# A change to a kernel

A Trainium2 kernel in raw Bass. Each change is traced through the code before it is run; then its result is given, and at the end why.

## The inputs

From the reference program:

~~~python
kernel_name = 'mk_adj_resnorm_d2_adj_r2_4a912c'
~~~

The reference program's inputs, by name, type and shape:

~~~text
x: float32 [5120, 64]
adj: float32 [5120, 5120]
L0_gnn_W_u: float32 [64, 64]
L0_gnn_diag_u: float32 [2048]
L0_gnn_par_u: float32 [2]
L0_gnn_W_i: float32 [64, 64]
L0_gnn_diag_i: float32 [3072]
L0_gnn_par_i: float32 [2]
L0_gnn_ln_gamma: float32 [64]
L0_gnn_ln_beta: float32 [64]
L1_gnn_t: float32 [1]
L1_gnn_B: float32 [64, 64]
L1_gnn_W1: float32 [65, 128]
L1_gnn_b1: float32 [128]
L1_gnn_W2: float32 [128, 64]
L1_gnn_b2: float32 [64]
~~~

## The kernel

This version passes the check below. Parts that the changes do not touch are left out, as marked.

~~~python
from contextlib import ExitStack
import concourse.bass as bass
from concourse import mybir
F32 = mybir.dt.float32
F32R = mybir.dt.float32r
ALU = mybir.AluOpType
ACT = mybir.ActivationFunctionType
AX = mybir.AxisListType
P = 128
D = 64
N = 5120
T = N // P
H = 128
USERS = 2048
LN_EPS = 1e-5
W = 256
NB = N // W
CH = W // P
G = 4
NG = T // G
RAW = 5
U = G // 2
NU = T // U
NAT = 5
DOUBLE = [NG - 1, NG - 2, 0]
P2_AFTER = {1: [0, 1], **{2 * g - 1: [g] for g in range(2, NG - 2)}, NU - 3: [NG - 2], NU - 1: [NG - 1]}
ADD_AFTER = {4: [0], 5: [1], **{2 * g + 3: [g] for g in range(2, NG - 2)}}
ADD_LATE_AFTER = {1: [NG - 2], 3: [NG - 1]}
ALONE = [NG - 2]
MAKE_Y_AFTER = 3
X_PARTS = [G, 3 * G, 6 * G, T]
ROUNDS = NG + 4
PIECES = 4
PW = N // PIECES
KP = PW // P
STAGE = 5
TB = 4
LAG = 3
FOLD = 832
SUM_AFTER = [1, 3, 6, 8]
EPI_AT = [4, 5, 6, *range(8, 20, 2), 36]
BANK_YT, BANK_Y = 0, 1
BANK_T = 2
BANK_P2 = 6
BANK_XST, BANK_E = 6, 7
BANK_H = 2
BANK_X1T, BANK_HID, BANK_Z, BANK_U = 4, 5, 0, 1
BANK_ACC = 6
BANK_OUT = 1
def build(nc, x, adj, W_u, diag_u, par_u, W_i, diag_i, par_i, ln_gamma, ln_beta, t, B, W1, b1, W2, b2, out):
    ctx = ExitStack()
    with ctx:
        def sb(name, shape, dt=F32, scope=ctx):
            return scope.enter_context(nc.sbuf_tensor(name, shape, dt))
        def sem(name):
            return ctx.enter_context(nc.semaphore(name))
        ps = ctx.enter_context(nc.psum_tensor("ps", [P, 8, 512], F32))
        ident = sb("ident", [P, P])
        ident_r = sb("ident_r", [P, P], F32R)
        X = sb("X", [P, T, D])
        stat = sb("stat", [P, T, 2 * D], F32R)
        hT = sb("hT", [P, N])
# ... lines 63 to 66 left out
        pp = sb("pp", [P, 2])
        gam = sb("gam", [P, D])
        bet = sb("bet", [P, D])
# ... lines 70 to 83 left out
        dump = hT[:, 0:G * (PW - FOLD)].rearrange("p (r c) -> p r c", r=G)
        accT = sb("accT", [P, G * P])
        with ExitStack() as first:
            AT = sb("AT", [P, NG + len(DOUBLE), 2, CH, G * P], F32R, first)
            raw = sb("raw", [P, RAW, G, W], scope=first)
            nat_hi = sb("nat_hi", [P, NAT, U, W], F32R, first)
            nat_lo = sb("nat_lo", [P, NAT, U, W], F32R, first)
            yT = sb("yT", [P, W], scope=first)
            ystat = sb("ystat", [P, CH, 2 * D], F32R, first)
        xs = hT[:, 0:2 * G * D].rearrange("p (s t d) -> p s t d", s=2, d=D)
        ef = hT[:, 2 * G * D:3 * G * D]
        xsT = hT[0:D, 3 * G * D:3 * G * D + G * P]
        SCRATCH = 3 * G * D + G * P
        with ExitStack() as second:
            raw2 = sb("raw2", [P, PIECES, G, PW], scope=second)
            s_hi = sb("s_hi", [P, STAGE, G * P], F32R, second)
            s_lo = sb("s_lo", [P, STAGE, G * P], F32R, second)
            Z = sb("Z", [P, T, D], scope=second)
            R = sb("R", [P, T, D], scope=second)
# ... lines 103 to 117 left out
        x_in = [sem(f"x_in{i}") for i in range(len(X_PARTS))]
        diag_turned, diag_made, B_turned, BT_made = sem("diag_turned"), sem("diag_made"), sem("B_turned"), sem("BT_made")
        raw_in = [sem(f"raw_in{s}") for s in range(RAW)]
        id_zero, id_made, id_round = sem("id_zero"), sem("id_made"), sem("id_round")
        pp_made, hb_made = sem("pp_made"), sem("hb_made")
        xs_made, xs_turned, xsT_copied, e_mm, e_made = (sem(n) for n in ("xs_made", "xs_turned", "xsT_copied", "e_mm", "e_made"))
        e_sum, e_hi = sem("e_sum"), sem("e_hi")
        x_doubled, base_made = sem("x_doubled"), sem("base_made")
        hT_zeroed, scratch_zeroed = sem("hT_zeroed"), sem("scratch_zeroed")
        hi_ready = sem("hi_ready")
        lo_dve, lo_pool = sem("lo_dve"), sem("lo_pool")
        t_done, at_ready = sem("t_done"), sem("at_ready")
        p1_done, yT_copied, y_turned = sem("p1_done"), sem("yT_copied"), sem("y_turned")
        y_hi, y_ready = sem("y_hi"), sem("y_ready")
        p2_done, h_added = sem("p2_done"), sem("h_added")
        add_made, centre_made, eps_set = sem("add_made"), sem("centre_made"), sem("eps_set")
        h_centred, sq1_made, sq1_summed, rstd1_ready, h_scaled = (
# ... lines 135 to 150 left out
        UT = USERS // P
        E_CONSTS, CONSTS = 7, 8
        RSTD_SCALE = float(D) ** 0.5
        EPI = len(EPI_AT)
        def slot_of(J, g):
            if g in DOUBLE:
                return g + (NG + DOUBLE.index(g) - g) * (J % 2)
            return g
        def acc(m):
            if isinstance(m, int):
                return ps[:, BANK_ACC + m % 2, :]
            return ps[:, bass.ds(m % 2 + BANK_ACC, 1), :].rearrange("p a c -> p (a c)")
        block = ctx.enter_context(nc.Block())
        @block.sync
        def _(sp):
            def load_x(i):
                tiles = slice(X_PARTS[i - 1] if i else 0, X_PARTS[i])
                sp.dma_start(X[:, tiles, :], x_v[:, tiles, :]).then_inc(x_in[i], 16)
            def load_consts():
                with nc.allow_non_contiguous_dma("small constants, once"):
                    for dst, src in (
                        (gam[:, :], ln_gamma.partition_broadcast(P)),
                        (b2r[:, :], b2.partition_broadcast(P)),
                        (Bs[:, :], B),
                        (w1[:, :], W1[0:D, :]),
                        (w1t[:, :], W1[D:D + 1, :].rearrange("a h -> h a")),
                        (b1c[:, :], b1.rearrange("(h a) -> h a", a=1)),
                        (tc[:, :], t.partition_broadcast(P)),
                        (w2[:, :], W2),
                    ):
                        sp.dma_start(dst, src).then_inc(consts_in, 16)
            def load_block(J, peeled):
                first_col = J * W if peeled else sp.snap(J * W)
                for g in range(NG):
                    if peeled and 1 <= g < len(X_PARTS):
                        load_x(g)
                    if peeled and g == RAW:
                        load_consts()
                    s = g % RAW
                    if not peeled or g >= RAW:
                        done = G // U * (NG * J + g - RAW + 1)
                        sp.wait_ge(lo_dve, done)
                        sp.wait_ge(lo_pool, done)
                    sp.dma_start(raw[:, s, :, :], adj_cols[:, g, :, bass.ds(first_col, W)]).then_inc(raw_in[s], 16)
            load_x(0)
            with nc.allow_non_contiguous_dma("small constants, once"):
                sp.dma_start(wu[:, :], W_u).then_inc(e_consts_in, 16)
                sp.dma_start(wi[:, :], W_i).then_inc(e_consts_in, 16)
                sp.dma_start(pars[:, 0:2], par_u.partition_broadcast(P)).then_inc(e_consts_in, 16)
            load_block(0, True)
            with sp.Fori(1, NB) as J:
                load_block(J, False)
            def load_piece(m, c):
                sp.dma_start(raw2[:, c, :, :], adj_cols[:, m, :, c * PW:(c + 1) * PW]).then_inc(raw2_in[c], 16)
            def store(m):
                first_tile = sp.snap(m * G) if not isinstance(m, int) else m * G
                sp.wait_ge(epi_link, EPI * (m + 1))
                sp.dma_start(out_v[:, bass.ds(first_tile, G), :], R[:, bass.ds(first_tile, G), :]).then_inc(stored, 16)
            for c in range(PIECES):
                last = -(-(c + 1) * G * PW // (2 * CH * G * P)) - 1
                sp.wait_ge(p2_done, NG * (NB - 1) + last + 1)
                load_piece(0, c)
            def load_group(m):
                for c in range(PIECES):
                    n = PIECES * (m - 1) + c
                    sp.wait_ge(turned, n + 1)
                    sp.wait_ge(fold1, n + 1)
                    sp.wait_ge(act_summed, n + 1)
                    load_piece(m, c)
            load_group(1)
# ... lines 221 to 224 left out
            store(NG - 1)
            sp.wait_ge(stored, 16 * NG)
        @block.scalar
        def _(act):
            with nc.allow_non_contiguous_dma("small constants, once"):
# ... lines 230 to 234 left out
                ):
                    act.dma_start(dst, src).then_inc(e_consts_in, 16)
            def copy_xsT(g):
                act.wait_ge(xs_turned, g + 1)
                if g:
                    act.wait_ge(e_mm, g)
                act.copy(xsT, ps[0:D, BANK_XST, :]).then_inc(xsT_copied, 1)
            def copy_yT(J):
                act.wait_ge(p1_done, NU * J)
                act.copy(yT[:, :], ps[:, BANK_YT, 0:W]).then_inc(yT_copied, 1)
            def keep_tiles(J, peeled):
                for g in range(NG):
                    for half in range(2):
                        if peeled and half and g + 2 < NG:
                            copy_xsT(g + 2)
                        u = 2 * (NG * J + g) + half
                        act.wait_ge(t_done, u + 1)
                        if not peeled and half == 0 and g not in DOUBLE:
                            act.wait_ge(p2_done, NG * (J - 1) + g + 1)
                        b0 = BANK_T + 2 * half
                        dst = AT[:, slot_of(J, g), :, :, half * 2 * P:(half + 1) * 2 * P]
                        act.copy(dst.rearrange("p h k (r i) -> p r (h k) i", r=2),
                                 ps[:, b0:b0 + 2, :].rearrange("p r (q i) -> p r q i", i=P)).then_inc(at_ready, 1)
            copy_xsT(0)
            copy_xsT(1)
            keep_tiles(0, True)
# ... lines 261 to 264 left out
            for i in range(ROUNDS):
                if 3 <= i < NG + 3:
                    g = i - 3
                    act.wait_ge(x1_turned, g + 1)
                    if g >= 1:
                        act.wait_ge(hid_mm, g)
                    act.copy(xT[:, :], ps[0:D, BANK_X1T, :]).then_inc(xT_copied, 1)
                if i < NG:
                    act.wait_ge(h_centred, i + 1)
# ... lines 274 to 298 left out
            def copy_acc(m):
                act.wait_ge(p3_done, T * m)
                act.copy(accT[:, :], acc(m - 1)).then_inc(acc_copied, 1)
            def split_hi(m, peeled):
                for k in range(T):
                    v = T * m + k
                    act.wait_ge(t2_done, v + 1)
                    if not peeled or k >= STAGE:
                        act.wait_ge(p3_done, v - STAGE + 1)
                    act.copy(s_hi[:, k % STAGE, :], ps[:, BANK_T + k % TB, :]).then_inc(hi2_ready, 1)
                    if k == LAG and not peeled:
                        copy_acc(m)
                    if k % KP in SUM_AFTER:
                        c, r = k // KP, SUM_AFTER.index(k % KP)
                        if r == 0:
                            act.wait_ge(raw2_in[c], 16 * (m + 1))
                            if not peeled or c:
                                act.wait_ge(act_summed, PIECES * m + c)
                        ins = act.activation(dump[:, r, :], raw2[:, c, r, FOLD:PW], ACT.Copy,
                                             accum_out=rsp[:, bass.ds(m * G + r, 1), PIECES + c])
# ... lines 319 to 325 left out
        def _(pool):
            pool.memset(ident[:, :], 0.0).then_inc(id_zero, 1)
            pool.wait_ge(id_zero, 1)
            pool.affine_select(out=ident[:, :], in_=ident[:, :], compare_op=ALU.not_equal, fill=1.0, base=0,
                               pattern=[[-1, P]], channel_multiplier=1).then_inc(id_made, 1)
            pool.wait_ge(id_made, 1)
            pool.tensor_tensor(add_halves[:, :], ident[:, 0:D], ident[:, D:2 * D], ALU.add).then_inc(add_made, 1)
            pool.memset(minus_half[:, :], -0.5).then_inc(half_made, 1)
            pool.memset(hT[:, SCRATCH:N], 0.0).then_inc(hT_zeroed, 1)
            def split_lo(J, u):
                half = u % 2
                pool.wait_ge(hi_ready, NU * J + u + 1)
                pool.tensor_tensor(nat_lo[:, u % NAT, 1, :], raw[:, u // 2 % RAW, half * U + 1, :],
                                   nat_hi[:, u % NAT, 1, :].bitcast(F32), ALU.subtract).then_inc(lo_pool, 1)
            for u in range(NU):
                split_lo(0, u)
                if u % 2:
                    g = u // 2
                    xg = X[:, g * G:(g + 1) * G, :]
                    pool.wait_ge(e_made, g + 1)
                    pool.tensor_tensor(xg, xg, xg, ALU.add).then_inc(x_doubled, 1)
                    pool.wait_ge(x_doubled, g + 1)
                    pool.tensor_tensor(xg, xg, bet[:, :].unsqueeze(1).to_broadcast([P, G, D]), ALU.add).then_inc(base_made, 1)
            with pool.Fori(1, NB) as J:
                for u in range(NU):
                    split_lo(J, u)
            pool.wait_ge(p1_done, NB * NU)
            pool.wait_ge(base_made, NG)
            pool.wait_ge(half_made, 1)
            pool.memset(sq[:, :, :, :], LN_EPS * D).then_inc(eps_set, 1)
            pool.memset(osq[:, :, D], LN_EPS * D).then_inc(eps_set, 1)
            def rstd_of(ln, ready):
                pool.tensor_tensor(rstd[:, ln, :], sqsum[:, ln, :], minus_half[:, :], ALU.pow).then_inc(ready, 1)
            for i in range(NG + 2):
                if i >= 2:
                    g = i - 2
                    pool.wait_ge(x1_ready, g + 1)
                    pool.tensor_tensor(R[:, g * G:(g + 1) * G, :], x1[:, g % 2, :, :],
                                       b2r[:, :].unsqueeze(1).to_broadcast([P, G, D]), ALU.add).then_inc(x1b_made, 1)
                if i < NG:
                    pool.wait_ge(sq1_summed, i + 1)
# ... lines 367 to 370 left out
            def rstd_of_out(m):
                pool.wait_ge(epi_link, EPI * m + EPI - 1)
                pool.tensor_tensor(ost[:, 2, :], ost[:, 1, :], minus_half[:, 0:G], ALU.pow).then_inc(orstd_ready, 1)
            def fold(m, peeled):
                for c in range(PIECES):
                    if not peeled and c == 2:
# ... lines 377 to 380 left out
                    if not peeled or c:
                        pool.wait_ge(fold_summed, n)
                    pool.tensor_tensor(f1[:, :, :], raw2[:, c, :, 0:q], raw2[:, c, :, q:2 * q], ALU.add).then_inc(fold1, 1)
                    pool.wait_ge(fold1, n + 1)
                    q //= 2
                    pool.tensor_tensor(f1[:, :, 0:q], f1[:, :, 0:q], f1[:, :, q:2 * q], ALU.add).then_inc(fold2, 1)
                    pool.wait_ge(fold2, n + 1)
                    q //= 2
                    pool.tensor_tensor(f1[:, :, 0:q], f1[:, :, 0:q], f1[:, :, q:2 * q], ALU.add).then_inc(fold3, 1)
            fold(0, True)
            with pool.Fori(1, NG) as m:
                fold(m, False)
            rstd_of_out(NG - 1)
        @block.vector
        def _(dve):
            dve.wait_ge(id_made, 1)
            dve.tensor_copy(ident_r[:, :], ident[:, :]).then_inc(id_round, 1)
            dve.wait_ge(e_consts_in, 16 * E_CONSTS)
            dve.tensor_tensor(pp[:, :], pars[:, 0:4:2], pars[:, 1:4:2], ALU.mult).then_inc(pp_made, 1)
            dve.wait_ge(diag_turned, 1)
            dve.tensor_copy(diag[:, :], ps[:, BANK_E, 0:T]).then_inc(diag_made, 1)
            dve.wait_ge(diag_made, 1)
            def scale_x(g):
                if g * G in [0] + X_PARTS:
                    dve.wait_ge(x_in[([0] + X_PARTS).index(g * G)], 16)
                if g >= 2:
                    dve.wait_ge(xs_turned, g - 1)
                dve.tensor_tensor(xs[:, g % 2, :, :], X[:, g * G:(g + 1) * G, :],
                                  diag[:, g * G:(g + 1) * G].unsqueeze(2).to_broadcast([P, G, D]),
                                  ALU.mult).then_inc(xs_made, 1)
            def make_e(g):
                who = 0 if g * G < UT else 1
                dve.wait_ge(e_mm, g + 1)
                if g == 0:
                    dve.wait_ge(pp_made, 1)
                else:
                    dve.wait_ge(e_made, g)
                dve.scalar_tensor_tensor(ef, ps[:, BANK_E, 0:G * D], pp[:, who:who + 1],
                                         X[:, g * G:(g + 1) * G, :].rearrange("p t d -> p (t d)"),
                                         ALU.mult, ALU.add).then_inc(e_sum, 1)
                dve.wait_ge(e_sum, g + 1)
                dst = stat[:, g * G:(g + 1) * G, :]
                ev = ef.rearrange("p (t d) -> p t d", d=D)
                dve.tensor_copy(dst[:, :, 0:D], ev).then_inc(e_hi, 1)
                dve.wait_ge(e_hi, g + 1)
                dve.tensor_tensor(dst[:, :, D:2 * D], ev, dst[:, :, 0:D].bitcast(F32), ALU.subtract).then_inc(e_made, 1)
            scale_x(0)
            scale_x(1)
            def split(J, u, peeled):
                n = NU * J + u
                g, half = u // 2, u % 2
                s = g % RAW
                if half == 0:
                    dve.wait_ge(raw_in[s], 16 * (NG // RAW * J + g // RAW + 1))
                if not peeled or u >= NAT:
                    dve.wait_ge(p1_done, n - NAT + 1)
                dve.tensor_copy(nat_hi[:, u % NAT, :, :], raw[:, s, half * U:(half + 1) * U, :]).then_inc(hi_ready, 1)
                dve.wait_ge(hi_ready, n + 1)
                dve.tensor_tensor(nat_lo[:, u % NAT, 0, :], raw[:, s, half * U, :], nat_hi[:, u % NAT, 0, :].bitcast(F32),
                                  ALU.subtract).then_inc(lo_dve, 1)
            def make_y(J):
                dve.wait_ge(y_turned, J)
                yv = ps[:, BANK_Y, 0:CH * D].rearrange("p (k d) -> p k d", d=D)
                dve.tensor_copy(ystat[:, :, 0:D], yv).then_inc(y_hi, 1)
                dve.wait_ge(y_hi, J)
                dve.tensor_tensor(ystat[:, :, D:2 * D], yv, ystat[:, :, 0:D].bitcast(F32), ALU.subtract).then_inc(y_ready, 1)
            def add_h(J, g):
                dve.wait_ge(p2_done, NG * (J - 1) + g + 1)
                cols = hT[:, g * G * P:(g + 1) * G * P]
                dve.tensor_tensor(cols, cols, ps[:, BANK_P2 + g % 2, :], ALU.add).then_inc(h_added, 1)
            def make_consts():
                dve.wait_ge(consts_in, 16 * CONSTS)
                dve.scalar_tensor_tensor(hbias[:, :], w1t[:, :], tc[:, 0:1], b1c[:, :], ALU.mult, ALU.add).then_inc(hb_made, 1)
                dve.wait_ge(add_made, 1)
                dve.tensor_scalar(centre[:, 0, :], add_halves[:, :], -1.0 / D, None, ALU.add).then_inc(centre_made, 1)
                dve.wait_ge(centre_made, 1)
                dve.tensor_tensor(centre[:, 1, :], centre[:, 0, :], gam[:, :], ALU.mult).then_inc(centre_made, 1)
            split(0, 0, True)
            split(0, 1, True)
            make_e(0)
            scale_x(2)
            split(0, 2, True)
            split(0, 3, True)
            for g in range(NG - 1):
                make_e(g + 1)
                if g == NG // 2:
# ... lines 467 to 469 left out
                if g + 2 == NG:
                    dve.wait_ge(e_made, NG)
                    dve.memset(hT[:, 0:SCRATCH], 0.0).then_inc(scratch_zeroed, 1)
                for u in (2 * g + 4, 2 * g + 5):
                    if u < NU:
                        split(0, u, True)
            dve.wait_ge(B_turned, 1)
            dve.tensor_copy(BTs[:, :], ps[0:D, BANK_E, 0:D]).then_inc(BT_made, 1)
            dve.wait_ge(hT_zeroed, 1)
            dve.wait_ge(scratch_zeroed, 1)
            def block_work(J, first):
                for u in range(NU):
                    split(J, u, False)
                    if not first:
                        for g in ADD_LATE_AFTER.get(u, []):
                            add_h(J - 1, g)
                    if u == MAKE_Y_AFTER:
                        make_y(J)
                    for g in ADD_AFTER.get(u, []):
                        add_h(J, g)
            block_work(1, True)
            with dve.Fori(2, NB) as J:
                block_work(J, False)
            for late in ADD_LATE_AFTER.values():
                for g in late:
                    add_h(NB - 1, g)
            make_y(NB)
            def inner_sum(dst, src):
                return dve.tensor_reduce(dst, src, AX.X, ALU.add)
            wide = [P, G, D]
            add_h(NB, 0)
            for i in range(ROUNDS):
                if 1 <= i < NG + 1:
# ... lines 503 to 508 left out
                    dve.scalar_tensor_tensor(ag, hv[:, :, 1, :], RSTD_SCALE,
                                             rstd[:, 0, :].unsqueeze(2).to_broadcast(wide),
                                             ALU.mult, ALU.mult).then_inc(h_scaled, 1)
                    dve.wait_ge(h_scaled, g + 1)
                    dve.tensor_tensor(ag, ag, X[:, g * G:(g + 1) * G, :], ALU.add).then_inc(a_ready, 1)
                if i >= 4:
                    g = i - 4
                    tiles = slice(g * G, (g + 1) * G)
                    dve.wait_ge(z_copied, g + 1)
                    dve.tensor_tensor(stat[:, tiles, D:2 * D], ps[:, BANK_Z, 0:G * D].rearrange("p (t d) -> p t d", d=D),
                                      stat[:, tiles, 0:D].bitcast(F32), ALU.subtract).then_inc(z_ready, 1)
                if 1 <= i < NG + 1:
                    dve.wait_ge(a_ready, i)
# ... lines 522 to 580 left out
            def split_lo(m, peeled):
                for k in range(T):
                    v = T * m + k
                    dve.wait_ge(hi2_ready, v + 1)
                    dve.tensor_tensor(s_lo[:, k % STAGE, :], ps[:, BANK_T + k % TB, :],
                                      s_hi[:, k % STAGE, :].bitcast(F32), ALU.subtract).then_inc(lo2_ready, 1)
                    if not peeled and k in EPI_AT:
                        epilogue(m - 1, EPI_AT.index(k))
                    if k % KP == KP - 1:
                        c = k // KP
                        dve.wait_ge(fold3, PIECES * m + c + 1)
                        inner_sum(rsp[:, bass.ds(m * G, G), c], f1[:, :, 0:FOLD // 8]).then_inc(fold_summed, 1)
            split_lo(0, True)
# ... lines 594 to 598 left out
        def _(pe):
            pe.wait_ge(id_made, 1)
            pe.wait_ge(e_consts_in, 16 * E_CONSTS)
            pe.transpose(ps[:, BANK_E, 0:T], diag_rows[:, :], ident[0:T, 0:T]).then_inc(diag_turned, 1)
            def turn_xs(g):
                pe.wait_ge(xs_made, g + 1)
                if g:
                    pe.wait_ge(xsT_copied, g)
                for r in range(G):
                    ins = pe.transpose(ps[0:D, BANK_XST, r * P:(r + 1) * P], xs[:, g % 2, r, :], ident[:, :])
                ins.then_inc(xs_turned, 1)
            def mm_e(g):
                pe.wait_ge(xsT_copied, g + 1)
                if g:
                    pe.wait_ge(e_sum, g)
                else:
                    pe.wait_ge(diag_made, 1)
                w = wu if g * G < UT else wi
                for r in range(G):
                    ins = pe.matmul(ps[:, BANK_E, r * D:(r + 1) * D], xsT[:, r * P:(r + 1) * P], w[:, :],
                                    start=True, stop=True)
                ins.then_inc(e_mm, 1)
            turn_xs(0)
            mm_e(0)
            turn_xs(1)
            def turn_tiles(J, u, peeled):
                n = NU * J + u
                pe.wait_ge(lo_dve, n + 1)
                pe.wait_ge(lo_pool, n + 1)
                if not peeled or u >= 2:
                    pe.wait_ge(at_ready, n - 1)
                for r in range(U):
                    for h, part in enumerate((nat_hi, nat_lo)):
                        for k in range(CH):
                            q = h * CH + k
                            ins = pe.transpose(ps[:, BANK_T + u % 2 * U + r, q * P:(q + 1) * P].bitcast(F32R),
                                               part[:, u % NAT, r, k * P:(k + 1) * P], ident_r[:, :])
                ins.then_inc(t_done, 1)
            def mm_y(u):
                for r in range(U):
                    i = u * U + r
                    for part in (nat_hi, nat_lo):
                        ins = pe.matmul(ps[:, BANK_YT, 0:W], stat[:, i, :], part[:, u % NAT, r, :],
                                        start=(i == 0 and part is nat_hi), stop=(i == T - 1 and part is nat_lo))
                ins.then_inc(p1_done, 1)
            def turn_y(J):
                pe.wait_ge(yT_copied, J)
                for k in range(CH):
                    ins = pe.matmul(ps[:, BANK_Y, k * D:(k + 1) * D], yT[:, k * P:(k + 1) * P], add_halves[:, :],
                                    start=True, stop=True)
                ins.then_inc(y_turned, 1)
            def mm_h(J, g):
                if g == 0:
                    pe.wait_ge(y_ready, J)
                pe.wait_ge(at_ready, 2 * (NG * (J - 1) + g + 1))
                if g >= 2:
                    pe.wait_ge(h_added, NG * (J - 1) + g - 1)
                for k in range(CH):
                    for h in range(2):
                        ins = pe.matmul(ps[:, BANK_P2 + g % 2, :], ystat[:, k, :], AT[:, slot_of(J - 1, g), h, k, :],
                                        start=(k == 0 and h == 0), stop=(k == CH - 1 and h == 1))
                ins.then_inc(p2_done, 1)
            def block_products(J):
                for u in range(NU):
                    if u // 2 in ALONE:
                        turn_tiles(J, u, False)
                    elif u % 2 == 0:
                        turn_tiles(J, u, False)
                        if u == 0:
                            turn_y(J)
                        turn_tiles(J, u + 1, False)
                    mm_y(u)
                    for g in P2_AFTER.get(u, []):
                        mm_h(J, g)
            pe.wait_ge(id_round, 1)
            for g in range(NG):
                if g == 0:
                    turn_tiles(0, 0, True)
                if g + 1 < NG:
                    mm_e(g + 1)
                if g:
                    turn_tiles(0, 2 * g, True)
                pe.wait_ge(e_made, g + 1)
                mm_y(2 * g)
                if g + 2 < NG:
                    turn_xs(g + 2)
                elif g + 1 == NG:
                    pe.wait_ge(consts_in, 16 * CONSTS)
                    pe.transpose(ps[0:D, BANK_E, 0:D], Bs[:, :], ident[0:D, 0:D]).then_inc(B_turned, 1)
                turn_tiles(0, 2 * g + 1, True)
                mm_y(2 * g + 1)
            pe.wait_ge(centre_made, 2)
            pe.wait_ge(BT_made, 1)
            with pe.Fori(1, NB) as J:
                block_products(J)
            turn_y(NB)
            def centre_h(g):
                pe.wait_ge(h_added, NG * (NB - 1) + g + 1)
                if g >= 2:
                    pe.wait_ge(h_scaled, g - 1)
                elif g == 0:
                    pe.wait_ge(at_ready, NB * NU)
                for r in range(G):
                    i = g * G + r
                    ins = pe.matmul(ps[:, BANK_H + g % 2, r * P:(r + 1) * P], hT[:, i * P:(i + 1) * P],
                                    centre[:, :, :].rearrange("p w d -> p (w d)"), start=True, stop=True)
                ins.then_inc(h_centred, 1)
            def turn_x1(g):
                pe.wait_ge(x1_ready, g + 1)
                if g:
                    pe.wait_ge(xT_copied, g)
                for r in range(G):
                    ins = pe.transpose(ps[0:D, BANK_X1T, r * P:(r + 1) * P], x1[:, g % 2, r, :], ident[:, :])
                ins.then_inc(x1_turned, 1)
            def mm_z(g):
                pe.wait_ge(xT_copied, g + 1)
                if g:
                    pe.wait_ge(z_copied, g)
                    pe.wait_ge(z_ready, g)
                for r in range(G):
                    ins = pe.matmul(ps[:, BANK_Z, r * D:(r + 1) * D], xT[:, r * P:(r + 1) * P], BTs[:, :],
                                    start=True, stop=True)
                ins.then_inc(z_mm, 1)
                if g:
                    pe.wait_ge(hid_made, g)
                pe.matmul(ps[:, BANK_HID, :], w1[:, :], xT[:, :], start=True, stop=True).then_inc(hid_mm, 1)
            def mm_u(g):
                pe.wait_ge(hid_made, g + 1)
                if g:
                    pe.wait_ge(r_ready, g)
                for r in range(G):
                    ins = pe.matmul(ps[:, BANK_U, r * D:(r + 1) * D], hid[:, r * P:(r + 1) * P], w2[:, :],
                                    start=True, stop=True)
                ins.then_inc(u_mm, 1)
# ... lines 733 to 745 left out
            def turn_chunk(m, k, peeled):
                v = T * m + k
                if k % KP == 0:
                    pe.wait_ge(raw2_in[k // KP], 16 * (m + 1))
                if not peeled or k >= TB:
                    pe.wait_ge(lo2_ready, v - TB + 1)
                for r in range(G):
                    ins = pe.transpose(ps[:, BANK_T + k % TB, r * P:(r + 1) * P],
                                       raw2[:, k // KP, r, (k % KP) * P:(k % KP + 1) * P], ident[:, :])
                ins.then_inc(t2_done, 1)
            def mm_az(m, k):
                pe.wait_ge(lo2_ready, T * m + k + 1)
                ins = pe.matmul(acc(m), stat[:, k, :], s_hi[:, k % STAGE, :], start=(k == 0), stop=False)
                if k % KP == KP - 1:
                    ins.then_inc(turned, 1)
                pe.matmul(acc(m), stat[:, k, :], s_lo[:, k % STAGE, :], start=False,
                          stop=(k == T - 1)).then_inc(p3_done, 1)
            def turn_out(m):
                pe.wait_ge(acc_copied, m)
                for r in range(G):
                    ins = pe.transpose(ps[:, BANK_OUT, r * P:(r + 1) * P], accT[:, r * P:(r + 1) * P], ident[:, :])
                ins.then_inc(o_turned, 1)
            def row_group(m, peeled):
                for k in range(T):
                    turn_chunk(m, k, peeled)
                    if k >= LAG:
                        mm_az(m, k - LAG)
                    elif not peeled:
                        mm_az(m - 1, T - LAG + k)
                    if k == LAG + 2 and not peeled:
                        turn_out(m)
# ... lines 777 to 786 left out
_INS = ["x", "adj", "L0_gnn_W_u", "L0_gnn_diag_u", "L0_gnn_par_u", "L0_gnn_W_i", "L0_gnn_diag_i", "L0_gnn_par_i",
        "L0_gnn_ln_gamma", "L0_gnn_ln_beta", "L1_gnn_t", "L1_gnn_B", "L1_gnn_W1", "L1_gnn_b1", "L1_gnn_W2", "L1_gnn_b2"]
def kernel(**inputs):
# ... lines 790 to 795 left out
    for name in _INS:
        a = _np.ascontiguousarray(inputs[name])
        arrays[f"in_{name}_dram"] = a
        args.append(nc.dram_tensor(f"in_{name}_dram", a.shape, _mybir.dt.from_np(a.dtype), kind="ExternalInput").ap())
    args.append(nc.dram_tensor("out_0_dram", (N, D), F32, kind="ExternalOutput").ap())
# ... lines 801 to 804 left out
~~~

## The check

Each version is built for the chip and then run in the instruction-level simulator with its race detector on. The run must end, and the outputs must be finite and agree with the reference within bounds. A version can fail by a data race, a semaphore race, a deadlock, NaN or inf, wrong values, a read of memory that it has not written, or a refusal by the build. The simulator fills memory that was never written with NaN and refuses most reads of bytes that still belong to an earlier tile.

## Change 1, to the kernel above

~~~diff
--- before.py
+++ after.py
@@ -18,16 +18,9 @@
 CH = W // P
 G = 4
 NG = T // G
-RAW = 5
-U = G // 2
-NU = T // U
-NAT = 5
-DOUBLE = [NG - 1, NG - 2, 0]
-P2_AFTER = {1: [0, 1], **{2 * g - 1: [g] for g in range(2, NG - 2)}, NU - 3: [NG - 2], NU - 1: [NG - 1]}
-ADD_AFTER = {4: [0], 5: [1], **{2 * g + 3: [g] for g in range(2, NG - 2)}}
-ADD_LATE_AFTER = {1: [NG - 2], 3: [NG - 1]}
-ALONE = [NG - 2]
-MAKE_Y_AFTER = 3
+RAW = NG
+DOUBLE = [0]
+HN = G * P // 2
 X_PARTS = [G, 3 * G, 6 * G, T]
 ROUNDS = NG + 4
 PIECES = 4
@@ -56,7 +49,6 @@
             return ctx.enter_context(nc.semaphore(name))
         ps = ctx.enter_context(nc.psum_tensor("ps", [P, 8, 512], F32))
         ident = sb("ident", [P, P])
-        ident_r = sb("ident_r", [P, P], F32R)
         X = sb("X", [P, T, D])
         stat = sb("stat", [P, T, 2 * D], F32R)
         hT = sb("hT", [P, N])
@@ -84,16 +76,14 @@
         dump = hT[:, 0:G * (PW - FOLD)].rearrange("p (r c) -> p r c", r=G)
         accT = sb("accT", [P, G * P])
         with ExitStack() as first:
-            AT = sb("AT", [P, NG + len(DOUBLE), 2, CH, G * P], F32R, first)
+            AT = sb("AT", [P, NG + len(DOUBLE), CH, G * P], scope=first)
             raw = sb("raw", [P, RAW, G, W], scope=first)
-            nat_hi = sb("nat_hi", [P, NAT, U, W], F32R, first)
-            nat_lo = sb("nat_lo", [P, NAT, U, W], F32R, first)
+            E = sb("E", [P, T, D], scope=first)
             yT = sb("yT", [P, W], scope=first)
-            ystat = sb("ystat", [P, CH, 2 * D], F32R, first)
+            y = sb("y", [P, CH, D], scope=first)
         xs = hT[:, 0:2 * G * D].rearrange("p (s t d) -> p s t d", s=2, d=D)
-        ef = hT[:, 2 * G * D:3 * G * D]
-        xsT = hT[0:D, 3 * G * D:3 * G * D + G * P]
-        SCRATCH = 3 * G * D + G * P
+        xsT = hT[0:D, 2 * G * D:2 * G * D + G * P]
+        SCRATCH = 2 * G * D + G * P
         with ExitStack() as second:
             raw2 = sb("raw2", [P, PIECES, G, PW], scope=second)
             s_hi = sb("s_hi", [P, STAGE, G * P], F32R, second)
@@ -118,17 +108,14 @@
         x_in = [sem(f"x_in{i}") for i in range(len(X_PARTS))]
         diag_turned, diag_made, B_turned, BT_made = sem("diag_turned"), sem("diag_made"), sem("B_turned"), sem("BT_made")
         raw_in = [sem(f"raw_in{s}") for s in range(RAW)]
-        id_zero, id_made, id_round = sem("id_zero"), sem("id_made"), sem("id_round")
+        id_zero, id_made = sem("id_zero"), sem("id_made")
         pp_made, hb_made = sem("pp_made"), sem("hb_made")
         xs_made, xs_turned, xsT_copied, e_mm, e_made = (sem(n) for n in ("xs_made", "xs_turned", "xsT_copied", "e_mm", "e_made"))
-        e_sum, e_hi = sem("e_sum"), sem("e_hi")
         x_doubled, base_made = sem("x_doubled"), sem("base_made")
         hT_zeroed, scratch_zeroed = sem("hT_zeroed"), sem("scratch_zeroed")
-        hi_ready = sem("hi_ready")
-        lo_dve, lo_pool = sem("lo_dve"), sem("lo_pool")
         t_done, at_ready = sem("t_done"), sem("at_ready")
         p1_done, yT_copied, y_turned = sem("p1_done"), sem("yT_copied"), sem("y_turned")
-        y_hi, y_ready = sem("y_hi"), sem("y_ready")
+        y_ready = sem("y_ready")
         p2_done, h_added = sem("p2_done"), sem("h_added")
         add_made, centre_made, eps_set = sem("add_made"), sem("centre_made"), sem("eps_set")
         h_centred, sq1_made, sq1_summed, rstd1_ready, h_scaled = (
@@ -184,13 +171,11 @@
                 for g in range(NG):
                     if peeled and 1 <= g < len(X_PARTS):
                         load_x(g)
-                    if peeled and g == RAW:
+                    if peeled and g == NG // 2:
                         load_consts()
                     s = g % RAW
-                    if not peeled or g >= RAW:
-                        done = G // U * (NG * J + g - RAW + 1)
-                        sp.wait_ge(lo_dve, done)
-                        sp.wait_ge(lo_pool, done)
+                    if not peeled:
+                        sp.wait_ge(p1_done, 2 * (NG * (J - 1) + g + 1))
                     sp.dma_start(raw[:, s, :, :], adj_cols[:, g, :, bass.ds(first_col, W)]).then_inc(raw_in[s], 16)
             load_x(0)
             with nc.allow_non_contiguous_dma("small constants, once"):
@@ -208,7 +193,7 @@
                 sp.dma_start(out_v[:, bass.ds(first_tile, G), :], R[:, bass.ds(first_tile, G), :]).then_inc(stored, 16)
             for c in range(PIECES):
                 last = -(-(c + 1) * G * PW // (2 * CH * G * P)) - 1
-                sp.wait_ge(p2_done, NG * (NB - 1) + last + 1)
+                sp.wait_ge(p2_done, 2 * (NG * (NB - 1) + last + 1))
                 load_piece(0, c)
             def load_group(m):
                 for c in range(PIECES):
@@ -240,21 +225,18 @@
                     act.wait_ge(e_mm, g)
                 act.copy(xsT, ps[0:D, BANK_XST, :]).then_inc(xsT_copied, 1)
             def copy_yT(J):
-                act.wait_ge(p1_done, NU * J)
+                act.wait_ge(p1_done, 2 * NG * J)
                 act.copy(yT[:, :], ps[:, BANK_YT, 0:W]).then_inc(yT_copied, 1)
             def keep_tiles(J, peeled):
                 for g in range(NG):
-                    for half in range(2):
-                        if peeled and half and g + 2 < NG:
-                            copy_xsT(g + 2)
-                        u = 2 * (NG * J + g) + half
-                        act.wait_ge(t_done, u + 1)
-                        if not peeled and half == 0 and g not in DOUBLE:
-                            act.wait_ge(p2_done, NG * (J - 1) + g + 1)
-                        b0 = BANK_T + 2 * half
-                        dst = AT[:, slot_of(J, g), :, :, half * 2 * P:(half + 1) * 2 * P]
-                        act.copy(dst.rearrange("p h k (r i) -> p r (h k) i", r=2),
-                                 ps[:, b0:b0 + 2, :].rearrange("p r (q i) -> p r q i", i=P)).then_inc(at_ready, 1)
+                    if peeled and g + 2 < NG:
+                        copy_xsT(g + 2)
+                    n = NG * J + g
+                    act.wait_ge(t_done, n + 1)
+                    if not peeled and g not in DOUBLE:
+                        act.wait_ge(p2_done, 2 * (NG * (J - 1) + g + 1))
+                    b0 = BANK_T + g % 2 * CH
+                    act.copy(AT[:, slot_of(J, g), :, :], ps[:, b0:b0 + CH, :]).then_inc(at_ready, 1)
             copy_xsT(0)
             copy_xsT(1)
             keep_tiles(0, True)
@@ -332,24 +314,13 @@
             pool.tensor_tensor(add_halves[:, :], ident[:, 0:D], ident[:, D:2 * D], ALU.add).then_inc(add_made, 1)
             pool.memset(minus_half[:, :], -0.5).then_inc(half_made, 1)
             pool.memset(hT[:, SCRATCH:N], 0.0).then_inc(hT_zeroed, 1)
-            def split_lo(J, u):
-                half = u % 2
-                pool.wait_ge(hi_ready, NU * J + u + 1)
-                pool.tensor_tensor(nat_lo[:, u % NAT, 1, :], raw[:, u // 2 % RAW, half * U + 1, :],
-                                   nat_hi[:, u % NAT, 1, :].bitcast(F32), ALU.subtract).then_inc(lo_pool, 1)
-            for u in range(NU):
-                split_lo(0, u)
-                if u % 2:
-                    g = u // 2
-                    xg = X[:, g * G:(g + 1) * G, :]
-                    pool.wait_ge(e_made, g + 1)
-                    pool.tensor_tensor(xg, xg, xg, ALU.add).then_inc(x_doubled, 1)
-                    pool.wait_ge(x_doubled, g + 1)
-                    pool.tensor_tensor(xg, xg, bet[:, :].unsqueeze(1).to_broadcast([P, G, D]), ALU.add).then_inc(base_made, 1)
-            with pool.Fori(1, NB) as J:
-                for u in range(NU):
-                    split_lo(J, u)
-            pool.wait_ge(p1_done, NB * NU)
+            for g in range(NG):
+                xg = X[:, g * G:(g + 1) * G, :]
+                pool.wait_ge(e_made, g + 1)
+                pool.tensor_tensor(xg, xg, xg, ALU.add).then_inc(x_doubled, 1)
+                pool.wait_ge(x_doubled, g + 1)
+                pool.tensor_tensor(xg, xg, bet[:, :].unsqueeze(1).to_broadcast([P, G, D]), ALU.add).then_inc(base_made, 1)
+            pool.wait_ge(p1_done, 2 * NB * NG)
             pool.wait_ge(base_made, NG)
             pool.wait_ge(half_made, 1)
             pool.memset(sq[:, :, :, :], LN_EPS * D).then_inc(eps_set, 1)
@@ -394,7 +365,6 @@
         @block.vector
         def _(dve):
             dve.wait_ge(id_made, 1)
-            dve.tensor_copy(ident_r[:, :], ident[:, :]).then_inc(id_round, 1)
             dve.wait_ge(e_consts_in, 16 * E_CONSTS)
             dve.tensor_tensor(pp[:, :], pars[:, 0:4:2], pars[:, 1:4:2], ALU.mult).then_inc(pp_made, 1)
             dve.wait_ge(diag_turned, 1)
@@ -413,39 +383,17 @@
                 dve.wait_ge(e_mm, g + 1)
                 if g == 0:
                     dve.wait_ge(pp_made, 1)
-                else:
-                    dve.wait_ge(e_made, g)
-                dve.scalar_tensor_tensor(ef, ps[:, BANK_E, 0:G * D], pp[:, who:who + 1],
-                                         X[:, g * G:(g + 1) * G, :].rearrange("p t d -> p (t d)"),
-                                         ALU.mult, ALU.add).then_inc(e_sum, 1)
-                dve.wait_ge(e_sum, g + 1)
-                dst = stat[:, g * G:(g + 1) * G, :]
-                ev = ef.rearrange("p (t d) -> p t d", d=D)
-                dve.tensor_copy(dst[:, :, 0:D], ev).then_inc(e_hi, 1)
-                dve.wait_ge(e_hi, g + 1)
-                dve.tensor_tensor(dst[:, :, D:2 * D], ev, dst[:, :, 0:D].bitcast(F32), ALU.subtract).then_inc(e_made, 1)
+                dve.scalar_tensor_tensor(E[:, g * G:(g + 1) * G, :].rearrange("p t d -> p (t d)"), ps[:, BANK_E, 0:G * D],
+                                         pp[:, who:who + 1], X[:, g * G:(g + 1) * G, :].rearrange("p t d -> p (t d)"),
+                                         ALU.mult, ALU.add).then_inc(e_made, 1)
             scale_x(0)
             scale_x(1)
-            def split(J, u, peeled):
-                n = NU * J + u
-                g, half = u // 2, u % 2
-                s = g % RAW
-                if half == 0:
-                    dve.wait_ge(raw_in[s], 16 * (NG // RAW * J + g // RAW + 1))
-                if not peeled or u >= NAT:
-                    dve.wait_ge(p1_done, n - NAT + 1)
-                dve.tensor_copy(nat_hi[:, u % NAT, :, :], raw[:, s, half * U:(half + 1) * U, :]).then_inc(hi_ready, 1)
-                dve.wait_ge(hi_ready, n + 1)
-                dve.tensor_tensor(nat_lo[:, u % NAT, 0, :], raw[:, s, half * U, :], nat_hi[:, u % NAT, 0, :].bitcast(F32),
-                                  ALU.subtract).then_inc(lo_dve, 1)
             def make_y(J):
                 dve.wait_ge(y_turned, J)
                 yv = ps[:, BANK_Y, 0:CH * D].rearrange("p (k d) -> p k d", d=D)
-                dve.tensor_copy(ystat[:, :, 0:D], yv).then_inc(y_hi, 1)
-                dve.wait_ge(y_hi, J)
-                dve.tensor_tensor(ystat[:, :, D:2 * D], yv, ystat[:, :, 0:D].bitcast(F32), ALU.subtract).then_inc(y_ready, 1)
+                dve.tensor_copy(y[:, :, :], yv).then_inc(y_ready, 1)
             def add_h(J, g):
-                dve.wait_ge(p2_done, NG * (J - 1) + g + 1)
+                dve.wait_ge(p2_done, 2 * (NG * (J - 1) + g + 1))
                 cols = hT[:, g * G * P:(g + 1) * G * P]
                 dve.tensor_tensor(cols, cols, ps[:, BANK_P2 + g % 2, :], ALU.add).then_inc(h_added, 1)
             def make_consts():
@@ -455,12 +403,8 @@
                 dve.tensor_scalar(centre[:, 0, :], add_halves[:, :], -1.0 / D, None, ALU.add).then_inc(centre_made, 1)
                 dve.wait_ge(centre_made, 1)
                 dve.tensor_tensor(centre[:, 1, :], centre[:, 0, :], gam[:, :], ALU.mult).then_inc(centre_made, 1)
-            split(0, 0, True)
-            split(0, 1, True)
             make_e(0)
             scale_x(2)
-            split(0, 2, True)
-            split(0, 3, True)
             for g in range(NG - 1):
                 make_e(g + 1)
                 if g == NG // 2:
@@ -470,29 +414,16 @@
                 if g + 2 == NG:
                     dve.wait_ge(e_made, NG)
                     dve.memset(hT[:, 0:SCRATCH], 0.0).then_inc(scratch_zeroed, 1)
-                for u in (2 * g + 4, 2 * g + 5):
-                    if u < NU:
-                        split(0, u, True)
             dve.wait_ge(B_turned, 1)
             dve.tensor_copy(BTs[:, :], ps[0:D, BANK_E, 0:D]).then_inc(BT_made, 1)
             dve.wait_ge(hT_zeroed, 1)
             dve.wait_ge(scratch_zeroed, 1)
-            def block_work(J, first):
-                for u in range(NU):
-                    split(J, u, False)
-                    if not first:
-                        for g in ADD_LATE_AFTER.get(u, []):
-                            add_h(J - 1, g)
-                    if u == MAKE_Y_AFTER:
-                        make_y(J)
-                    for g in ADD_AFTER.get(u, []):
-                        add_h(J, g)
-            block_work(1, True)
-            with dve.Fori(2, NB) as J:
-                block_work(J, False)
-            for late in ADD_LATE_AFTER.values():
-                for g in late:
-                    add_h(NB - 1, g)
+            def block_work(J):
+                make_y(J)
+                for g in range(NG):
+                    add_h(J, g)
+            with dve.Fori(1, NB) as J:
+                block_work(J)
             make_y(NB)
             def inner_sum(dst, src):
                 return dve.tensor_reduce(dst, src, AX.X, ALU.add)
@@ -610,7 +541,7 @@
             def mm_e(g):
                 pe.wait_ge(xsT_copied, g + 1)
                 if g:
-                    pe.wait_ge(e_sum, g)
+                    pe.wait_ge(e_made, g)
                 else:
                     pe.wait_ge(diag_made, 1)
                 w = wu if g * G < UT else wi
@@ -621,26 +552,24 @@
             turn_xs(0)
             mm_e(0)
             turn_xs(1)
-            def turn_tiles(J, u, peeled):
-                n = NU * J + u
-                pe.wait_ge(lo_dve, n + 1)
-                pe.wait_ge(lo_pool, n + 1)
-                if not peeled or u >= 2:
+            def turn_tiles(J, g, peeled):
+                n = NG * J + g
+                pe.wait_ge(raw_in[g], 16 * (J + 1))
+                if not peeled or g >= 2:
                     pe.wait_ge(at_ready, n - 1)
-                for r in range(U):
-                    for h, part in enumerate((nat_hi, nat_lo)):
-                        for k in range(CH):
-                            q = h * CH + k
-                            ins = pe.transpose(ps[:, BANK_T + u % 2 * U + r, q * P:(q + 1) * P].bitcast(F32R),
-                                               part[:, u % NAT, r, k * P:(k + 1) * P], ident_r[:, :])
+                for k in range(CH):
+                    for r in range(G):
+                        ins = pe.transpose(ps[:, BANK_T + g % 2 * CH + k, r * P:(r + 1) * P],
+                                           raw[:, g, r, k * P:(k + 1) * P], ident[:, :])
                 ins.then_inc(t_done, 1)
-            def mm_y(u):
-                for r in range(U):
-                    i = u * U + r
-                    for part in (nat_hi, nat_lo):
-                        ins = pe.matmul(ps[:, BANK_YT, 0:W], stat[:, i, :], part[:, u % NAT, r, :],
-                                        start=(i == 0 and part is nat_hi), stop=(i == T - 1 and part is nat_lo))
-                ins.then_inc(p1_done, 1)
+            def mm_y(g):
+                for r in range(G):
+                    i = g * G + r
+                    half = r % 2 * D
+                    ins = pe.matmul(ps[half:half + D, BANK_YT, 0:W], E[:, i, :], raw[:, g, r, :],
+                                    start=(i < 2), stop=(i >= T - 2))
+                    if r >= G - 2:
+                        ins.then_inc(p1_done, 1)
             def turn_y(J):
                 pe.wait_ge(yT_copied, J)
                 for k in range(CH):
@@ -650,43 +579,39 @@
             def mm_h(J, g):
                 if g == 0:
                     pe.wait_ge(y_ready, J)
-                pe.wait_ge(at_ready, 2 * (NG * (J - 1) + g + 1))
+                pe.wait_ge(at_ready, NG * (J - 1) + g + 1)
                 if g >= 2:
                     pe.wait_ge(h_added, NG * (J - 1) + g - 1)
-                for k in range(CH):
-                    for h in range(2):
-                        ins = pe.matmul(ps[:, BANK_P2 + g % 2, :], ystat[:, k, :], AT[:, slot_of(J - 1, g), h, k, :],
-                                        start=(k == 0 and h == 0), stop=(k == CH - 1 and h == 1))
-                ins.then_inc(p2_done, 1)
+                for c in range(2):
+                    for k in range(CH):
+                        ins = pe.matmul(ps[k * D:(k + 1) * D, BANK_P2 + g % 2, c * HN:(c + 1) * HN], y[:, k, :],
+                                        AT[:, slot_of(J - 1, g), k, c * HN:(c + 1) * HN], start=True, stop=True)
+                        if c:
+                            ins.then_inc(p2_done, 1)
             def block_products(J):
-                for u in range(NU):
-                    if u // 2 in ALONE:
-                        turn_tiles(J, u, False)
-                    elif u % 2 == 0:
-                        turn_tiles(J, u, False)
-                        if u == 0:
-                            turn_y(J)
-                        turn_tiles(J, u + 1, False)
-                    mm_y(u)
-                    for g in P2_AFTER.get(u, []):
-                        mm_h(J, g)
-            pe.wait_ge(id_round, 1)
+                for g in range(NG):
+                    turn_tiles(J, g, False)
+                    if g == 0:
+                        turn_y(J)
+                    mm_y(g)
+                    if g == 0:
+                        mm_h(J, 0)
+                    if g + 1 < NG:
+                        mm_h(J, g + 1)
             for g in range(NG):
                 if g == 0:
                     turn_tiles(0, 0, True)
                 if g + 1 < NG:
                     mm_e(g + 1)
                 if g:
-                    turn_tiles(0, 2 * g, True)
+                    turn_tiles(0, g, True)
                 pe.wait_ge(e_made, g + 1)
-                mm_y(2 * g)
+                mm_y(g)
                 if g + 2 < NG:
                     turn_xs(g + 2)
                 elif g + 1 == NG:
                     pe.wait_ge(consts_in, 16 * CONSTS)
                     pe.transpose(ps[0:D, BANK_E, 0:D], Bs[:, :], ident[0:D, 0:D]).then_inc(B_turned, 1)
-                turn_tiles(0, 2 * g + 1, True)
-                mm_y(2 * g + 1)
             pe.wait_ge(centre_made, 2)
             pe.wait_ge(BT_made, 1)
             with pe.Fori(1, NB) as J:
@@ -697,7 +622,7 @@
                 if g >= 2:
                     pe.wait_ge(h_scaled, g - 1)
                 elif g == 0:
-                    pe.wait_ge(at_ready, NB * NU)
+                    pe.wait_ge(at_ready, NB * NG)
                 for r in range(G):
                     i = g * G + r
                     ins = pe.matmul(ps[:, BANK_H + g % 2, r * P:(r + 1) * P], hT[:, i * P:(i + 1) * P],
~~~

### Trace

1. The diff, in order.
   - Constants: `RAW = NG` (10), `DOUBLE = [0]`, `HN` = 256; the schedule tables go.
   - `ident_r` goes. `AT` becomes F32 `[P, 11, CH, 512]`, `raw` has ten slots, `nat_hi`/`nat_lo` go, and `E` and `y` replace the split operands.
   - `ef` goes; `xsT` and `SCRATCH` move inside `hT`.
   - Semaphores `e_sum`, `e_hi`, `hi_ready`, `lo_*`, `y_hi` and `id_round` go.
   - SP: block reloads wait on `p1_done`; the `raw2` waits on `p2_done` are doubled.
   - ACT: one copy per group into `AT`, banks 2-3 or 4-5.
   - Pool: the low split goes. DVE: `make_e`, `make_y` and `block_work` are simplified.
   - PE: fp32 transposes, column-tiled `mm_y` (bank 0) and `mm_h` (banks 6-7), two increments per group.

2. Removed semaphores. `id_round` goes with its PE wait. `e_sum` is replaced by `e_made` in `mm_e`. The waits on `hi_ready`, `lo_dve`, `lo_pool` and `y_hi` go with their increments. No printed wait is left without a producer.

3. `raw`. Does any slot get overwritten early? Slot g of block J waits `p1_done` ≥ 2*(10(J-1)+g+1). For J=1, g=0 this is 2, met by both of group 0's marked matmuls (r=2, 3). The transposes precede them on PE, and the Trainium skill's TensorE page states that matmuls complete in program order. For J=19, g=9 it is 380, the whole of block 18. `raw_in[g]` reaches 16*(J+1) with one DMA in flight per semaphore. This is ordered.

4. `mm_y` in bank 0. Is the start flag right for two halves? i=0 clears and writes partitions 0-63, i=1 partitions 64-127, and later tiles alternate without start. The Trainium skill's PSUM page gives clearing per bank and quadrant, so the halves do not disturb each other. `turn_y` adds the halves through `add_halves`. Operands are fp32 in SBUF with 256 columns, which is legal. `E` is written by `make_e` under `e_made` before each first use. `turn_y(J)` waits `yT_copied` before `mm_y(0)` restarts the bank.

5. `mm_h`. c=0 writes columns 0-255 for k=0 on partitions 0-63 and k=1 on 64-127; c=1 writes columns 256-511. Its start clears bits, not data, and nothing accumulates, so the c=0 columns survive. `hT` then holds the two k parts in its halves, which `centre` sums. `p2_done` rises by 2 per group. `add_h(1,0)` waits 2 and `add_h(1,9)` waits 20, both halves covered.

6. Banks 6-7 across blocks. Group 0 has no `h_added` wait. It waits `y_ready` J instead, and `make_y(J)` follows all of `add_h(J-1, ...)` on the FIFO DVE queue. `add_h(J,8)` rereads `hT` columns from `add_h(J-1,8)`: `mm_h(J,8)` waits `h_added` ≥ 10(J-1)+7, beyond that earlier addition. This closes.

7. `AT` inside the loop. `slot_of(J, 0)` alternates 0 and 10; other groups reuse slot g. The copy at (J,g) waits `p2_done` 2*(10(J-1)+g+1), the completion of `mm_h(J,g)`. Can this block PE? `turn_tiles(J,g)` needs copy (J,g-2), which needs `mm_h(J,g-2)`, issued in iteration g-3 (or in iteration 0 for groups 0 and 1). `turn_tiles(J,0)` needs copy (J-1,8), fed by `mm_h(J-1,8)` in iteration 7. There is no cycle.

8. Peeled block. `copy_xsT(2)` precedes the first tile copy; PE issues `turn_xs(2)` in iteration 0 and only needs `at_ready` ≥ 1 at `turn_tiles(0,2)`. That progresses. `xsT` ends at column 1024, equal to the new `SCRATCH`, so Pool's memset does not touch it.

9. Space. The first scope takes 45056 + 40960 + 10240 + 1024 + 512 = 97792 B, less than before. No space refusal follows from it.

10. `AT` against `raw2`. Both are the first tensor of a scope, and `second` opens after `first` closes, so `raw2` takes `AT`'s start address. The load is gated by these lines:
   `last = -(-(c + 1) * G * PW // (2 * CH * G * P)) - 1`
   `sp.wait_ge(p2_done, 2 * (NG * (NB - 1) + last + 1))`
   Does the divisor still equal one `AT` slot? Before, a slot held 2*CH*G*P = 2048 elements. Now `[CH, G * P]` holds 1024, yet the divisor stays 2048. A piece is G*PW = 5120 elements.
   - c=0: bytes 0-20479, that is slots 0-4 of 4096 B each. `last` = ceil(2.5)-1 = 2. The wait is 2*(190+3) = 386, which shows groups 0-2 of the last products done.
   - c=1: slots 5-9. `last` = 4, so the wait is 390, which shows groups 0-4 done.
   - c=2: slot 10 and part of `raw`; slot 10 belongs to group 0 of block 19 and is done.
   - c=3: `last` = 9, everything done.

11. Does anything else hold piece 0 back from slots 3 and 4? `mm_h(NB,3)` reads `AT[:, slot_of(19, 3), ...]`, which is slot 3, and `mm_h(NB,4)` reads slot 4. Their completions bring `p2_done` to 388 and 390. SP has only the wait for 386 before `load_piece(0, 0)`. Its earlier waits concern `p1_done`, which says nothing of these products. `mm_h(NB,3)` itself waits on `h_added` and `at_ready`, not on `raw2_in`, so the read and the DMA write are unordered. The PE lines that call `mm_h(NB, g)` are left out, but the `p2_done` totals and `add_h(NB, 0)` require those calls. Piece 1 is worse: slots 5-9 are all read after its gate of 390.

12. The loop's banks, counts and operands close, while the `raw2` gate counts slots twice their actual size. The first `raw2` piece is free to overwrite `AT` slots 3 and 4 under the last block's products. The missing order exists on every schedule, and the race detector should report it before the wrong `hT` reaches an output. `epilogue`, `fold` and `split_hi` are partly left out and do not bear on this. Forecast: a data race in SBUF between SP's load and PE's reads of `AT`.

Verdict before the run: it fails with a data race (chance of passing: 4 in 100).

### Result

The version was refused by the build.

~~~text
AssertionError: matmul with a register-addressed operand needs every operand at partition 0; out starts at partition 64
  line 529, in build: @block.tensor
  line 618, in _: block_products(J)
  line 598, in block_products: mm_h(J, 0)
  line 587, in mm_h: ins = pe.matmul(ps[k * D:(k + 1) * D, BANK_P2 + g % 2, c * HN:(c + 1) * HN], y[:, k, :],
~~~

## Trying a fix

The build stops at `mm_h(J, 0)`: a matmul with a register-addressed operand has `out` starting at partition 64. `DOUBLE = [0]` makes `slot_of(J - 1, 0)` depend on `J % 2`. In PE's `Fori`, `J` is a register, so group 0's `AT` address is too, while the change's column tiling puts `k` = 1 at `k * D` = 64. Other groups have fixed slots. The repair must give group 0 one as well: `DOUBLE = []` does, without unrolling PE's loop, and the existing `p2_done` wait then guards its reuse. Separately, the refusal hid the fault of steps 10 and 11: the `raw2` divisor counts 2048 elements per slot instead of 1024. Halving it alone gives `last` = 14 for `c` = 2, a wait for 410 out of 400, so a cap is needed.

~~~diff
--- before.py
+++ after.py
@@ -20,5 +20,5 @@
 NG = T // G
 RAW = NG
-DOUBLE = [0]
+DOUBLE = []
 HN = G * P // 2
 X_PARTS = [G, 3 * G, 6 * G, T]
@@ -193,5 +193,5 @@
                 sp.dma_start(out_v[:, bass.ds(first_tile, G), :], R[:, bass.ds(first_tile, G), :]).then_inc(stored, 16)
             for c in range(PIECES):
-                last = -(-(c + 1) * G * PW // (2 * CH * G * P)) - 1
+                last = min(NG - 1, -(-(c + 1) * G * PW // (CH * G * P)) - 1)
                 sp.wait_ge(p2_done, 2 * (NG * (NB - 1) + last + 1))
                 load_piece(0, c)
~~~

All `AT` slots become fixed, so no matmul mixes a register address with partition 64. ACT's copy for group 0 now waits for `mm_h(J, 0)`, which PE issues before `turn_tiles(J, 2)` needs that copy; `copy_yT(J)` likely precedes `keep_tiles`. The `raw2` waits become 390, 400, 400, 400, covering `AT`, `raw` and `E` by PE order. The remaining risk is a left-out line or another build rule on column-tiled fp32 matmuls. Chance of passing: 83 in 100.

The patched version passed the check.

The pass confirms that a fixed slot for group 0 cures the refusal; nothing was run on a chip. The slot hunk was never run without the `raw2` hunk, so that race stays unproven. "covering `AT`, `raw` and `E`" names too much: `raw2` ends at byte 81920, where `E` begins. The order of `copy_yT(J)` was a guess at left-out lines. The patch gives up group 0's spare slot. "The repair must give group 0 one as well" is too strong: with PE's loop unrolled, `J` would be a Python number and the spare slot could stay, though that was not run.

## Why change 1 failed

The rule comes from the message alone: in a matmul, a register-addressed operand requires every operand to start at partition 0. The passing kernel used the same `slot_of` operand safely because its output, `ps[:, BANK_P2 + g % 2, :]`, starts at partition 0. `mm_y(0)`, traced earlier in the same loop, also writes a half at 64, but with Python indices only, and raised nothing.

On a chip. The build refuses this version, so no program exists and nothing reaches a chip.

The trace in hindsight. Step 5 set out the outputs ("k=1 on 64-127") and step 7 the slots ("`slot_of(J, 0)` alternates 0 and 10"), but neither put them into one instruction. Step 7 treated the slot as a number, although `with pe.Fori(1, NB) as J:` makes it a run-time address. Step 12's "The loop's banks, counts and operands close" was therefore false. The printed lines showed the pairing; the prohibition itself needed knowledge of the builder.

Steps 10 and 11 recount correctly, and the race they name is likely but was not run, since the build stopped first. The patched version closes that gap too: its gates cover every `AT` slot that a piece overwrites.

Step 7 also gives every copy a `p2_done` wait. Group 0 had none in the failing version, because `g not in DOUBLE` excludes it; this does not change the result, and in the patched version the statement holds.

To carry over. When any operand of a matmul inside a `Fori` loop, its output included, is moved off partition 0, check whether any operand of that matmul is addressed through a register such as the loop variable, a double-buffer slot included: the builder here refuses that pair.
